# Reordering the per-step ScalarE and VectorE schedules: channel-norm pass split in two, the two reciprocals separated

A Trainium2 kernel in raw Bass, reviewed for correctness before it was run.

## The reference

~~~python
import numpy as np
import jax
import jax.numpy as jnp
def _softmax(x, axis=-1):
    return jax.nn.softmax(x, axis=axis)
def _gelu(x):
    return jax.nn.gelu(x, approximate=True)
def _silu(x):
    return jax.nn.silu(x)
def _sigmoid(x):
    return jax.nn.sigmoid(x)
def _layernorm(x, axis=-1, eps=1e-5):
    m = jnp.mean(x, axis=axis, keepdims=True)
    v = jnp.var(x, axis=axis, keepdims=True)
    return (x - m) / jnp.sqrt(v + eps)
def _scatter_add(tgt, idx, src, axis=0):
    return tgt.at[idx].add(src)
def _segment_sum(src, seg, n):
    return jax.ops.segment_sum(src, seg, n)
kernel_name = 'mk_metaformer_d1_conv_nhwc96_1182cf'
def setup_inputs(seed: int = 0):
    np.random.seed(seed)
    _w = jnp.asarray
    def _rec_inputs():
        import jax
        import jax.numpy as jnp
        _gk = jax.random.key(seed)
        x = 0.0001108 + 1 * jax.random.normal(jax.random.fold_in(_gk, 1), (32, 112, 112, 96), jnp.float32)
        return x
    x = _rec_inputs()
    def _L0_conv_setup():
        import jax, jax.numpy as jnp
        import numpy as np
        CH = 96
        key = jax.random.key(seed)
        x = jax.random.normal(key, (32, 112, 112, CH), dtype=jnp.float32)
        base = jnp.array([[1.0, 0.0, -1.0], [0.0, 1.0, 0.0], [-1.0, 0.0, 1.0]], dtype=jnp.float32)
        kernel = jnp.tile(base[:, :, None, None], (1, 1, 1, CH))
        return {'x': x, 'kernel': kernel}
    _L0_conv_all = _L0_conv_setup()
    _L0_conv_in = {k: v for k, v in _L0_conv_all.items() if k in ('kernel', )}
    del _L0_conv_all
    def _L0_ffn_setup():
        import jax, jax.numpy as jnp
        import numpy as np
        def _float_quantize(x, exp_bits, man_bits):
            bias = 2 ** (exp_bits - 1) - 1
            _, e = jnp.frexp(x)
            e = e - 1
            e = jnp.maximum(e, 1 - bias)
            scale = jnp.exp2((e - man_bits).astype(x.dtype))
            q = jnp.round(x / scale) * scale
            max_val = jnp.asarray((2.0 - 2.0 ** (-man_bits)) * 2.0 ** bias, x.dtype)
            q = jnp.where(jnp.abs(q) > max_val, jnp.sign(q) * jnp.inf, q)
            return jnp.where(x == 0, jnp.zeros_like(x), q)
        EXP_MUL, MAN_MUL = (5, 2)
        EXP_ACC, MAN_ACC = (5, 10)
        q_mul = lambda x: _float_quantize(x, EXP_MUL, MAN_MUL)
        q_acc = lambda x: _float_quantize(x, EXP_ACC, MAN_ACC)
        def _qlinear(x, W, b):
            y = q_acc(jnp.einsum('bsk,nk->bsn', q_mul(x), q_mul(W)))
            return q_acc(y + q_mul(b))
        key = jax.random.key(seed)
        ks = jax.random.split(key, 5)
        n_embd, hidden = (96, 4 * 96)
        B, S = (16, 4096)
        s_in = 1.0 / np.sqrt(n_embd)
        s_h = 1.0 / np.sqrt(hidden)
        return {'x': jax.random.normal(ks[0], (B, S, n_embd), jnp.float32), 'W1': jax.random.normal(ks[1], (hidden, n_embd), jnp.float32) * s_in, 'b1': jax.random.normal(ks[2], (hidden,), jnp.float32) * s_in, 'W2': jax.random.normal(ks[3], (n_embd, hidden), jnp.float32) * s_h, 'b2': jax.random.normal(ks[4], (n_embd,), jnp.float32) * s_h}
    _L0_ffn_all = _L0_ffn_setup()
    _L0_ffn_in = {k: v for k, v in _L0_ffn_all.items() if k in ('W1', 'b1', 'W2', 'b2', )}
    del _L0_ffn_all
    return {
        "x": x,
        "L0_conv_kernel": _L0_conv_in["kernel"],
        "L0_ffn_W1": _L0_ffn_in["W1"],
        "L0_ffn_b1": _L0_ffn_in["b1"],
        "L0_ffn_W2": _L0_ffn_in["W2"],
        "L0_ffn_b2": _L0_ffn_in["b2"],
    }
def reference(x, L0_conv_kernel, L0_ffn_W1, L0_ffn_b1, L0_ffn_W2, L0_ffn_b2):
    import jax
    import jax.numpy as jnp
    def _L0_conv_ref(x, kernel):
        import jax, jax.numpy as jnp
        import numpy as np
        CH = 96
        y = jax.lax.conv_general_dilated(x, kernel, window_strides=(1, 1), padding='SAME', dimension_numbers=('NHWC', 'HWIO', 'NHWC'), feature_group_count=CH)
        return y + x
    def _L0_ffn_ref(x, W1, b1, W2, b2):
        import jax, jax.numpy as jnp
        import numpy as np
        def _float_quantize(x, exp_bits, man_bits):
            bias = 2 ** (exp_bits - 1) - 1
            _, e = jnp.frexp(x)
            e = e - 1
            e = jnp.maximum(e, 1 - bias)
            scale = jnp.exp2((e - man_bits).astype(x.dtype))
            q = jnp.round(x / scale) * scale
            max_val = jnp.asarray((2.0 - 2.0 ** (-man_bits)) * 2.0 ** bias, x.dtype)
            q = jnp.where(jnp.abs(q) > max_val, jnp.sign(q) * jnp.inf, q)
            return jnp.where(x == 0, jnp.zeros_like(x), q)
        EXP_MUL, MAN_MUL = (5, 2)
        EXP_ACC, MAN_ACC = (5, 10)
        q_mul = lambda x: _float_quantize(x, EXP_MUL, MAN_MUL)
        q_acc = lambda x: _float_quantize(x, EXP_ACC, MAN_ACC)
        def _qlinear(x, W, b):
            y = q_acc(jnp.einsum('bsk,nk->bsn', q_mul(x), q_mul(W)))
            return q_acc(y + q_mul(b))
        h = jax.nn.relu(_qlinear(x, W1, b1))
        y = _qlinear(h, W2, b2)
        return y
    def _gn(v, G=32, eps=1e-5):
        B_, H_, W_, C_ = v.shape
        g = v.reshape(B_, H_, W_, G, C_ // G)
        m = jnp.mean(g, axis=(1, 2, 4), keepdims=True)
        s = jnp.var(g, axis=(1, 2, 4), keepdims=True)
        return ((g - m) / jnp.sqrt(s + eps)).reshape(v.shape)
    def _ln_c(v, eps=1e-6):
        m = jnp.mean(v, axis=-1, keepdims=True)
        s = jnp.var(v, axis=-1, keepdims=True)
        return (v - m) / jnp.sqrt(s + eps)
    def _ln_t(v, eps=1e-5):
        m = jnp.mean(v, axis=-1, keepdims=True)
        s = jnp.var(v, axis=-1, keepdims=True)
        return (v - m) / jnp.sqrt(s + eps)
    def _to_tokens(v):
        B_, H_, W_, C_ = v.shape
        return v.reshape(B_, H_ * W_, C_)
    def _from_tokens(t, like):
        return t.reshape(like.shape)
    x = x + _L0_conv_ref(_ln_c(x), L0_conv_kernel)
    t = _to_tokens(x)
    t = t + _L0_ffn_ref(_ln_t(t), L0_ffn_W1, L0_ffn_b1, L0_ffn_W2, L0_ffn_b2)
    x = _from_tokens(t, x)
    return x
_drawn_inputs = setup_inputs
def setup_inputs(seed=0):
    import zlib
    import numpy as np
    out = dict(_drawn_inputs(seed))
    spreads = {}
    factors = {'L0_ffn_b2': 4.08}
    for name, (base, spread) in spreads.items():
        noise = np.random.default_rng([zlib.crc32(name.encode()), seed]).standard_normal(out[name].shape)
        drawn = base * np.exp(spread * noise) if base else spread * noise
        out[name] = jnp.asarray(drawn.astype(out[name].dtype))
    for name, factor in factors.items():
        out[name] = (out[name] * factor).astype(out[name].dtype)
    return out
~~~

## The kernel before

This version passed the check below.

~~~python
from contextlib import ExitStack
import concourse.bass as bass
from concourse import mybir
F32 = mybir.dt.float32
F16 = mybir.dt.float16
BF16 = mybir.dt.bfloat16
F8 = mybir.dt.float8e5
I16 = mybir.dt.int16
U16 = mybir.dt.uint16
ALU = mybir.AluOpType
ACT = mybir.ActivationFunctionType
DY = 3
DX = 3
PAIR = 2
CG = 1
TAPS = PAIR * DX
IMGS = 2
CW = 8
HALF = CW // 2
BAND_RING = 3
NORM_RING = 2
FFN_RING = 7
ACT_COLS = 5
EPS_C = 1e-6
EPS_T = 1e-5
ROUND8 = 2.0 ** 31
def metaformer(nc, x, conv_kernel, w1, b1, w2, b2, bands, out):
    B, H, W, C = x.shape
    HID = w1.shape[0]
    P = 128
    J = HID // P
    CHUNKS = W // CW
    UNIT = IMGS * CHUNKS
    GROUPS = C // PAIR
    NB = C * DX
    TOK = CW * H
    assert W % CW == 0 and C % PAIR == 0 and HID % P == 0 and HALF * H <= 512 and PAIR * IMGS * W <= 512
    assert B % IMGS == 0 and 2 * GROUPS % BAND_RING == 0
    assert 2 * UNIT % NORM_RING == 0 and 2 * UNIT % FFN_RING == 0
    with ExitStack() as ctx:
        def sb(name, shape, dt):
            return ctx.enter_context(nc.sbuf_tensor(name, shape, dt))
        def ps(name, shape, dt=F32):
            return ctx.enter_context(nc.psum_tensor(name, shape, dt))
        def sem(name):
            return ctx.enter_context(nc.semaphore(name))
        images = sb("images", [H, 2, IMGS, C, W], F32)
        xf = sb("xf", [P, FFN_RING, CW, C], F32)
        xn = sb("xn", [H, NORM_RING, CW, C], F32)
        band_ring = sb("band_ring", [H, BAND_RING, TAPS, H], F32)
        hid = sb("hid", [P, 2, J * TOK + P - H], F16)
        xt = sb("xt", [P, 2, TOK // 2], U16)
        xq = sb("xq", [H, 2, HALF, P], BF16)
        y = sb("y", [H, 2, CW, C], F16)
        w1t = sb("w1t", [C, HID], F16)
        w2t = sb("w2t", [P, J, C], F16)
        b1q = sb("b1q", [P, J], F32)
        b2q = sb("b2q", [H, C], F16)
        ident = sb("ident", [P, P], BF16)
        stats = sb("stats", [H, 2, 2, CW, 3], F32)
        std = sb("std", [H, 2, 2, CW], F32)
        rstd = sb("rstd", [H, 2, CW], F32)
        neg_mean = sb("neg_mean", [H, 2, CW], F32)
        eps = sb("eps", [H, 2], F32)
        conv_ps = ps("conv_ps", [P, 2, 512])
        hid_ps = ps("hid_ps", [P, 2, 2, 512])
        xt_ps = ps("xt_ps", [P, 1024], BF16)
        y_ps = ps("y_ps", [P, 512])
        rstd_t = xt_ps[0:H, 512:512 + 2 * CW].bitcast(F32)
        xq_8 = xq[:, :, :, :].bitcast(F8).rearrange("p b v (c o) -> p b v c o", o=2)
        xt_8 = xt[:, :, :].bitcast(F8).rearrange("p b (v h o) -> p b v o h", v=HALF, o=2)
        STAGED_FROM = UNIT
        QUARTERS = 4
        QGROUPS = GROUPS // QUARTERS
        QB = NB // QUARTERS
        band_stage = images[:, 1, :, :, :].rearrange("p i c w -> p (i c w)")[:, 0:2 * QB * H] \
            .rearrange("p (s g n h) -> p s g n h", s=2, g=QGROUPS, h=H)
        xf_flat = xf[:, :, :, :].rearrange("p r w c -> p (r w c)")
        free = [0]
        def staged(parts, n):
            a = xf_flat[0:parts, free[0]:free[0] + n]
            free[0] += n
            assert free[0] <= FFN_RING * CW * C
            return a
        ones = staged(H, 2 * H)
        PARTS = 3
        part_rows = [slice(32 * k, 32 * k + DY) for k in range(PARTS)]
        KP = 32 * (PARTS - 1) + DY
        shift = staged(KP, H).bitcast(BF16)
        is_centre = staged(KP, 1)
        taps_in = staged(KP, NB)
        taps = staged(KP, NB)
        part = staged(KP, NB).bitcast(BF16)[:, 0:NB]
        taps_16 = staged(KP, NB).bitcast(BF16)[:, 0:NB]
        w1f = staged(P, J * C).rearrange("p (j c) -> p j c", j=J)
        w2f = staged(C, HID)
        w_16 = staged(P, HID).bitcast(BF16)[:, 0:HID]
        w_8 = staged(P, HID).bitcast(F8)[:, 0:HID]
        b1_in = staged(P, J)
        b1_8 = staged(P, J).bitcast(F8)[:, 0:J]
        b2_in = staged(H, C)
        b2_8 = staged(H, C).bitcast(F8)[:, 0:C]
        SETUP_COLS = 4
        SETUPS = H // SETUP_COLS
        STEP_SETUPS = 5
        band_ps = [bank[0:H, 0:SETUP_COLS * QB] for bank in (conv_ps[:, 0], conv_ps[:, 1], y_ps)]
        w1_in, w2_in, small_in, taps_sem = sem("w1_in"), sem("w2_in"), sem("small_in"), sem("taps_in")
        consts = sem("consts")
        prep = sem("prep")
        w_mm, w_copied = sem("w_mm"), sem("w_copied")
        band_mm = sem("band_mm")
        band_col = [sem("band_col_dve"), sem("band_col_act")]
        bands_out = [sem(f"bands_out{i}") for i in range(QUARTERS)]
        xn_in = [sem(f"xn_in{i}") for i in range(NORM_RING)]
        xf_in = [sem(f"xf_in{i}") for i in range(FFN_RING)]
        x_out = [sem(f"x_out{i}") for i in range(FFN_RING)]
        band_in = [sem(f"band_in{i}") for i in range(BAND_RING)]
        conv_mm, conv_saved, with_conv = sem("conv_mm"), sem("conv_saved"), sem("with_conv")
        stats_done, std_done, rstd_done, neg_done = sem("stats_done"), sem("std_done"), sem("rstd_done"), sem("neg_done")
        normed = [sem("normed_act"), sem("normed_dve")]
        xq_done, xt_mm, xt_copied = sem("xq_done"), sem("xt_mm"), sem("xt_copied")
        hid_mm, hid_cast, hid_biased, hid_quant = sem("hid_mm"), sem("hid_cast"), sem("hid_biased"), sem("hid_quant")
        y_mm, y_cast, y_biased, summed = sem("y_mm"), sem("y_cast"), sem("y_biased"), sem("summed")
        LOOP = 2 * UNIT
        FFN_AT = UNIT
        CONV_AT = -2
        NORM_AT = -UNIT - 2
        LOOP_AT = FFN_AT + 4
        TOTAL = B * CHUNKS
        LAST = max(0, (TOTAL + NORM_AT - 2 - LOOP_AT) // LOOP)
        END = FFN_AT + TOTAL + 4
        def ffn_in(t):
            return 0 <= t - FFN_AT < TOTAL
        def norm_in(t):
            return 0 <= t - NORM_AT < TOTAL
        def conv_channels(t):
            m, k = divmod(t - CONV_AT, UNIT)
            return range(C * k // UNIT, C * (k + 1) // UNIT) if 0 <= m < B // IMGS else range(0)
        def saved_in(t, lo, hi):
            return [ch // PAIR for ch in conv_channels(t)[lo:hi] if ch % PAIR == PAIR - 1]
        def wait(eng, s, n):
            if not (isinstance(n, int) and n <= 0):
                eng.wait_ge(s, n)
        def chunk_at(e):
            k = e % CHUNKS
            return (e // UNIT) % 2, e // CHUNKS % IMGS, slice(CW * k, CW * k + CW)
        def dma_count(r, e, ring, per=LOOP):
            return (per // ring) * 16 * r + 16 * (e // ring + 1)
        def setups(c, t):
            n = STEP_SETUPS * (t - NORM_AT)
            return range(n, min(n + STEP_SETUPS, QUARTERS * SETUPS)) if c == t and n >= 0 else range(0)
        def run(eng, step):
            for c in range(NORM_AT - 1, LOOP_AT):
                step(0, c, c)
            if LAST:
                with eng.Fori(0, LAST) as r:
                    for c in range(LOOP_AT, LOOP_AT + LOOP):
                        step(r, c, c)
            for c in range(LOOP_AT, END - LOOP * LAST):
                step(LAST, c, LOOP * LAST + c)
        with nc.Block() as block:
            @block.gpsimd
            def _(pool):
                for i, v in enumerate((EPS_T, EPS_C)):
                    op = pool.memset(eps[:, i:i + 1], v)
                op.then_inc(consts, 1)
                pool.memset(ones, 1.0).then_inc(consts, 1)
                pool.memset(ident[:, :], 1.0).then_inc(consts, 1)
                pool.memset(shift, 0.0).then_inc(consts, 1)
                pool.memset(taps_16, 0.0).then_inc(consts, 1)
                pool.wait_ge(consts, 5)
                for k, rows in enumerate(part_rows):
                    if k:
                        pool.wait_ge(consts, 5 + 2 * k)
                    pool.affine_select(out=shift[rows, :], in_=ones[rows, :], pattern=[[1, 2 * H]],
                                       compare_op=ALU.is_equal, fill=0.0, base=-(H - 2),
                                       channel_multiplier=-1).then_inc(consts, 1)
                    pool.affine_select(out=is_centre[rows, :], in_=ones[rows, 0:1], pattern=[[1, 1]],
                                       compare_op=ALU.is_equal, fill=0.0, base=1,
                                       channel_multiplier=-1).then_inc(consts, 1)
                pool.wait_ge(consts, 11)
                pool.affine_select(out=ident[:, :], in_=ident[:, :], pattern=[[1, P]], compare_op=ALU.is_equal,
                                   fill=0.0, base=0, channel_multiplier=-1).then_inc(consts, 1)
                pool.memset(xq[:, :, :, C:P], 0.0).then_inc(consts, 1)
                pool.memset(hid[:, :, J * TOK:], 0.0).then_inc(consts, 1)
                def add_conv(r, c):
                    e = c + 2 - FFN_AT
                    b, i, cols = chunk_at(e)
                    if e % UNIT == 0:
                        wait(pool, conv_saved, GROUPS * (2 * r + e // UNIT + 1))
                    pool.wait_ge(xf_in[e % FFN_RING], dma_count(r, e, FFN_RING))
                    x2 = xf[0:H, e % FFN_RING]
                    pool.tensor_tensor(x2, x2, images[:, b, i, :, cols].rearrange("p c w -> p w c"),
                                       ALU.add).then_inc(with_conv, 1)
                def add_ffn(r, c, t):
                    e = c - 3 - FFN_AT
                    if norm_in(t - 1):
                        wait(pool, normed[1], LOOP * r + c - NORM_AT)
                    wait(pool, y_biased, LOOP * r + e + 1)
                    res = xf[0:H, e % FFN_RING]
                    pool.tensor_tensor(res, res, y[:, e % 2], ALU.add).then_inc(summed, CW)
                def step(r, c, t):
                    if ffn_in(t - 3):
                        add_ffn(r, c, t)
                    if ffn_in(t + 2):
                        add_conv(r, c)
                run(pool, step)
            @block.sync
            def _(sp):
                for rows in part_rows:
                    sp.dma_start(taps_in[rows, :].rearrange("p (d c) -> p d c", d=DX),
                                 conv_kernel.rearrange("y x i c -> y x (i c)")).then_inc(taps_sem, 16)
                sp.dma_start(w1f, w1.rearrange("(j p) c -> p j c", p=P)).then_inc(w1_in, 16)
                with nc.allow_non_contiguous_dma(reason="384 biases, once"):
                    sp.dma_start(b1_in[:, :], b1.rearrange("(j p) -> p j", p=P)).then_inc(small_in, 16)
                sp.dma_start(b2_in, b2.rearrange("(a c) -> a c", a=1).broadcast_to([H, C])).then_inc(small_in, 16)
                sp.dma_start(w2f, w2).then_inc(w2_in, 16)
                def chunk_of(dram, r, e):
                    n, cols = e // CHUNKS, chunk_at(e)[2]
                    if isinstance(r, int):
                        return dram[2 * IMGS * r + n, :, cols, :]
                    return dram[bass.ds(2 * IMGS * r + n, 1), :, cols, :].rearrange("b h w c -> (b h) w c")
                def step(r, c, t):
                    if norm_in(t + 1):
                        e = c + 1 - NORM_AT
                        for s in normed:
                            wait(sp, s, LOOP * r + e - NORM_RING + 1)
                        sp.dma_start(xn[:, e % NORM_RING], chunk_of(x, r, e)).then_inc(xn_in[e % NORM_RING], 16)
                    if ffn_in(t + 3):
                        e = c + 3 - FFN_AT
                        wait(sp, x_out[e % FFN_RING], dma_count(r, e - FFN_RING, FFN_RING))
                    if ffn_in(t - 3):
                        e = c - 3 - FFN_AT
                        wait(sp, summed, CW * (LOOP * r + e + 1))
                        sp.dma_start(chunk_of(out, r, e), xf[0:H, e % FFN_RING]).then_inc(x_out[e % FFN_RING], 16)
                    if ffn_in(t + 3):
                        e = c + 3 - FFN_AT
                        sp.dma_start(xf[0:H, e % FFN_RING], chunk_of(x, r, e)).then_inc(xf_in[e % FFN_RING], 16)
                    for ch in conv_channels(t + 1):
                        if ch % PAIR == 0:
                            n = GROUPS * ((c + 1 - CONV_AT) // UNIT) + ch // PAIR
                            wait(sp, conv_mm, 2 * GROUPS * r + n - BAND_RING + 1)
                            sp.dma_start(band_ring[:, n % BAND_RING], bands[ch // PAIR]) \
                                .then_inc(band_in[n % BAND_RING], 16)
                done = {(SETUPS * (q + 1) - 1) // STEP_SETUPS + NORM_AT: q for q in range(QUARTERS)}
                for c in range(NORM_AT - 1, LOOP_AT):
                    if c == CONV_AT - 1:
                        for s in bands_out:
                            sp.wait_ge(s, 16)
                    step(0, c, c)
                    if c in done:
                        q = done[c]
                        for s in band_col:
                            sp.wait_ge(s, SETUPS // 2 * (q + 1))
                        sp.dma_start(bands[QGROUPS * q:QGROUPS * (q + 1)].rearrange("g h n k -> h g n k"),
                                     band_stage[:, q % 2]).then_inc(bands_out[q], 16)
                if LAST:
                    with sp.Fori(0, LAST) as r:
                        for c in range(LOOP_AT, LOOP_AT + LOOP):
                            step(r, c, c)
                for c in range(LOOP_AT, END - LOOP * LAST):
                    step(LAST, c, LOOP * LAST + c)
                for i in range(FFN_RING):
                    sp.wait_ge(x_out[i], dma_count(0, TOTAL - 1 - (TOTAL - 1 - i) % FFN_RING, FFN_RING))
            @block.tensor
            def _(pe):
                pe.wait_ge(consts, 14)
                pe.wait_ge(prep, 2)
                for j in range(J):
                    mm = pe.matmul(hid_ps[0:C, 0, 0, P * j:P * j + P], w_16[:, C * j:C * j + C], ident[:, :],
                                   start=True, stop=True)
                mm.then_inc(w_mm, 1)
                pe.wait_ge(prep, 4)
                for j in range(J):
                    mm = pe.matmul(hid_ps[:, 1, 0, C * j:C * j + C], w_16[0:C, P * j:P * j + P], ident[0:C, 0:C],
                                   start=True, stop=True)
                mm.then_inc(w_mm, 1)
                pe.wait_ge(prep, 31)
                pe.wait_ge(w_copied, 2)
                def build(n):
                    q, i = divmod(n, SETUPS)
                    if n >= 3:
                        pe.wait_ge(band_col[(n - 3) % 2], (n - 3) // 2 + 1)
                    for a in range(SETUP_COLS):
                        h = SETUP_COLS * i + a
                        mm = pe.matmul(band_ps[n % 3][:, QB * a:QB * (a + 1)], shift[:, H - 1 - h:2 * H - 1 - h],
                                       taps_16[:, QB * q:QB * (q + 1)], start=True, stop=True)
                    mm.then_inc(band_mm, 1)
                def to_channels(r, c):
                    e = c - FFN_AT
                    wait(pe, xq_done, LOOP * r + e + 1)
                    wait(pe, xt_copied, LOOP * r + e)
                    for v in range(HALF):
                        mm = pe.matmul(xt_ps[:, H * v:H * v + H], xq[:, c % 2, v, :], ident[0:H, 0:H],
                                       start=True, stop=True, is_transpose=True)
                    mm.then_inc(xt_mm, 1)
                def ffn1_free(r, c, j):
                    if j == 0:
                        wait(pe, xt_copied, LOOP * r + c - FFN_AT + 1)
                    wait(pe, hid_cast, J * (LOOP * r + c - FFN_AT) + max(0, j - 1))
                def ffn1(r, c, j):
                    k = (J * (c - FFN_AT) + j) % 2
                    for u in range(2):
                        mm = pe.matmul(hid_ps[:, k, u, 0:HALF * H], w1t[:, P * j:P * j + P],
                                       xt_8[0:C, c % 2, HALF // 2 * u:HALF // 2 * (u + 1)], start=True, stop=True)
                    mm.then_inc(hid_mm, 1)
                def ffn2(r, c, u):
                    n = 2 * (LOOP * r + c - FFN_AT) + u
                    if u == 0:
                        wait(pe, hid_quant, LOOP * r + c - FFN_AT + 1)
                    wait(pe, y_cast, n)
                    for w in range(HALF):
                        tok = (HALF * u + w) * H
                        for j in range(J):
                            mm = pe.matmul(y_ps[:, C * w:C * w + C], hid[:, c % 2, TOK * j + tok:TOK * j + tok + P],
                                           w2t[:, j, :], start=(j == 0), stop=(j == J - 1))
                    mm.then_inc(y_mm, 1)
                def conv(r, c, t, ch, next_waits):
                    m = (c - CONV_AT) // UNIT
                    g, i = divmod(ch, PAIR)
                    n = GROUPS * m + g
                    if i == 0:
                        if g == 0:
                            if t == CONV_AT:
                                for s in band_col:
                                    pe.wait_ge(s, QUARTERS * SETUPS // 2)
                            for s in normed:
                                wait(pe, s, LOOP * r + UNIT * (m + 1))
                        wait(pe, conv_saved, 2 * GROUPS * r + n - 1)
                        pe.wait_ge(band_in[n % BAND_RING], dma_count(r, n, BAND_RING, 2 * GROUPS))
                    dst = conv_ps[0:H, n % 2, IMGS * W * i:IMGS * W * (i + 1)].rearrange("p (m w) -> p m w", m=IMGS)
                    for dx in (1, 0, 2):
                        if dx == 2 and next_waits:
                            next_waits()
                        lo, hi = max(0, 1 - dx), min(W, W + 1 - dx)
                        mm = pe.matmul(dst[:, :, lo:hi], band_ring[:, n % BAND_RING, PAIR * dx + i, :],
                                       images[:, m % 2, :, ch, lo + dx - 1:hi + dx - 1], start=(dx == 1),
                                       stop=(dx == 2), skip_group_check=True)
                    if i == PAIR - 1:
                        mm.then_inc(conv_mm, 1)
                def convs(r, c, t, lo, hi, next_waits=None):
                    chans = conv_channels(t)[lo:hi]
                    for ch in chans:
                        conv(r, c, t, ch, next_waits if ch == chans[-1] else None)
                    if next_waits and not len(chans):
                        next_waits()
                def step(r, c, t):
                    now, before = ffn_in(t), ffn_in(t - 1)
                    for n in setups(c, t):
                        build(n)
                    if now:
                        to_channels(r, c)
                    convs(r, c, t, 0, 1, (lambda: ffn1_free(r, c, 0)) if now else None)
                    if now:
                        ffn1(r, c, 0)
                        ffn1(r, c, 1)
                    convs(r, c, t, 1, 3, (lambda: ffn1_free(r, c, 2)) if now else None)
                    if now:
                        ffn1(r, c, 2)
                    if before:
                        ffn2(r, c - 1, 0)
                    convs(r, c, t, 3, C)
                    if before:
                        ffn2(r, c - 1, 1)
                run(pe, step)
            @block.scalar
            def _(act):
                act.wait_ge(w_mm, 1)
                nc.scalar.activation(w1t[:, :], hid_ps[0:C, 0, 0, 0:HID], ACT.Identity).then_inc(w_copied, 1)
                act.wait_ge(w_mm, 2)
                nc.scalar.activation(w2t[:, :, :], hid_ps[:, 1, 0, 0:J * C].rearrange("p (j c) -> p j c", j=J),
                                     ACT.Identity).then_inc(w_copied, 1)
                def build(n):
                    q, i = divmod(n, SETUPS)
                    act.wait_ge(band_mm, n + 1)
                    if q >= 2 and i == 1:
                        act.wait_ge(bands_out[q - 2], 16)
                    nc.scalar.activation(band_stage[:, q % 2, :, :, SETUP_COLS * i:SETUP_COLS * (i + 1)],
                                         band_ps[n % 3].rearrange("p (h g n) -> p g n h", h=SETUP_COLS, n=TAPS),
                                         ACT.Identity).then_inc(band_col[1], 1)
                def copy_xt(r, c):
                    e = c - FFN_AT
                    wait(act, xt_mm, LOOP * r + e + 1)
                    nc.scalar.activation(xt[:, c % 2], xt_ps[:, 0:TOK // 2].bitcast(U16),
                                         ACT.Identity).then_inc(xt_copied, 1)
                def cast_hid(r, c, j):
                    k = (J * (c - FFN_AT) + j) % 2
                    wait(act, hid_mm, J * (LOOP * r + c - FFN_AT) + j + 1)
                    if j == 0:
                        wait(act, y_mm, 2 * (LOOP * r + c - FFN_AT) - 2)
                    nc.scalar.activation(hid[:, c % 2, TOK * j:TOK * (j + 1)].rearrange("p (u n) -> p u n", u=2),
                                         hid_ps[:, k, :, 0:HALF * H], ACT.Identity).then_inc(hid_cast, 1)
                def cast_y(r, c, u):
                    n = 2 * (LOOP * r + c - FFN_AT) + u
                    wait(act, y_mm, n + 1)
                    if u == 0:
                        wait(act, summed, CW * (LOOP * r + c - FFN_AT - 1))
                    nc.scalar.activation(y[:, c % 2, HALF * u:HALF * u + HALF, :],
                                         y_ps[0:H, 0:HALF * C].rearrange("p (w c) -> p w c", c=C),
                                         ACT.Identity).then_inc(y_cast, 1)
                def normalise(r, c):
                    e = c - NORM_AT
                    b, i, cols = chunk_at(e)
                    wait(act, neg_done, LOOP * r + e + 1)
                    wait(act, with_conv, LOOP * r + e - LOOP + 1)
                    if e == STAGED_FROM:
                        for s in bands_out:
                            act.wait_ge(s, 16)
                    for w in range(ACT_COLS):
                        op = nc.scalar.activation(images[:, b, i, :, cols.start + w], xn[:, e % NORM_RING, w, :],
                                                  ACT.Identity, bias=neg_mean[:, c % 2, w:w + 1],
                                                  scale=rstd[:, c % 2, w:w + 1])
                    op.then_inc(normed[0], 1)
                def save_conv(r, c, t, lo, hi):
                    m = (c - CONV_AT) // UNIT
                    for g in saved_in(t, lo, hi):
                        n = GROUPS * m + g
                        wait(act, conv_mm, 2 * GROUPS * r + n + 1)
                        nc.scalar.activation(
                            images[:, m % 2, :, PAIR * g:PAIR * (g + 1), :].rearrange("p i c w -> p c i w"),
                            conv_ps[0:H, n % 2, 0:PAIR * IMGS * W].rearrange("p (c i w) -> p c i w", c=PAIR,
                                                                             i=IMGS),
                            ACT.Identity).then_inc(conv_saved, 1)
                def deviation(r, c, t):
                    wait(act, stats_done, LOOP * r + c - NORM_AT + 1)
                    for i, there in enumerate((ffn_in(t + 1), norm_in(t))):
                        if there:
                            op = nc.scalar.activation(std[:, c % 2, i, :], stats[:, c % 2, i, :, 2], ACT.Sqrt,
                                                      bias=eps[:, i:i + 1], scale=1.0 / C)
                    op.then_inc(std_done, 1)
                def step(r, c, t):
                    now, before, norm = ffn_in(t), ffn_in(t - 1), norm_in(t)
                    for n in setups(c, t):
                        if n % 2:
                            build(n)
                    if ffn_in(t + 1) or norm:
                        deviation(r, c, t)
                    if now:
                        copy_xt(r, c)
                    save_conv(r, c - 1, t - 1, 3, C)
                    if now:
                        cast_hid(r, c, 0)
                    save_conv(r, c, t, 0, 1)
                    if now:
                        cast_hid(r, c, 1)
                    save_conv(r, c, t, 1, 3)
                    if before:
                        cast_y(r, c - 1, 0)
                    if now:
                        cast_hid(r, c, 2)
                    if norm:
                        normalise(r, c)
                    if before:
                        cast_y(r, c - 1, 1)
                run(act, step)
            @block.vector
            def _(dve):
                dve.wait_ge(w1_in, 16)
                dve.tensor_copy(w_8[:, 0:J * C], w1f.rearrange("p j c -> p (j c)"),
                                saturate=False).then_inc(prep, 1)
                dve.wait_ge(prep, 1)
                dve.tensor_copy(w_16[:, 0:J * C], w_8[:, 0:J * C]).then_inc(prep, 1)
                dve.wait_ge(w_mm, 1)
                dve.wait_ge(w2_in, 16)
                dve.tensor_copy(w_8[0:C, :], w2f, saturate=False).then_inc(prep, 1)
                dve.wait_ge(prep, 3)
                dve.tensor_copy(w_16[0:C, :], w_8[0:C, :]).then_inc(prep, 1)
                dve.wait_ge(taps_sem, 16 * PARTS)
                dve.wait_ge(consts, 14)
                for rows in part_rows:
                    tv = taps[rows, :].rearrange("p (g d i) -> p d g i", d=DX, i=PAIR)
                    ti = taps_in[rows, :].rearrange("p (d g i) -> p d g i", d=DX, i=PAIR)
                    lo = GROUPS // 2
                    for d in range(DX):
                        for half in range(2):
                            gs = slice(lo * half, lo * (half + 1))
                            if d == 1:
                                op = dve.tensor_scalar(tv[:, d, gs], ti[:, d, gs], is_centre[rows, :], None, ALU.add)
                            else:
                                op = dve.tensor_copy(tv[:, d, gs], ti[:, d, gs])
                            op.then_inc(prep, 1)
                steps = 4 + 2 * DX * PARTS
                for k in range(PARTS):
                    dve.wait_ge(prep, steps)
                    for rows in part_rows[k:]:
                        dst = taps_16 if rows is part_rows[k] else part
                        dve.tensor_copy(dst[rows, :], taps[rows, :]).then_inc(prep, 1)
                        steps += 1
                    dve.wait_ge(prep, steps)
                    for rows in part_rows[k + 1:]:
                        dve.tensor_tensor(taps[rows, :], taps[rows, :], part[rows, :], ALU.subtract).then_inc(prep, 1)
                        steps += 1
                dve.wait_ge(small_in, 32)
                dve.tensor_copy(b1_8[:, :], b1_in[:, :], saturate=False).then_inc(prep, 1)
                dve.tensor_copy(b2_8, b2_in, saturate=False).then_inc(prep, 1)
                dve.wait_ge(prep, 33)
                dve.tensor_copy(b1q[:, :], b1_8[:, :]).then_inc(prep, 1)
                dve.tensor_copy(b2q[:, :], b2_8).then_inc(prep, 1)
                def build(n):
                    q, i = divmod(n, SETUPS)
                    dve.wait_ge(band_mm, n + 1)
                    if q >= 2 and i == 0:
                        dve.wait_ge(bands_out[q - 2], 16)
                    dve.tensor_copy(band_stage[:, q % 2, :, :, SETUP_COLS * i:SETUP_COLS * (i + 1)],
                                    band_ps[n % 3].rearrange("p (h g n) -> p g n h", h=SETUP_COLS, n=TAPS)) \
                        .then_inc(band_col[0], 1)
                def add_bias(r, c, j):
                    n = J * (LOOP * r + c - FFN_AT) + j
                    wait(dve, hid_cast, n + 1)
                    part_j = hid[:, c % 2, TOK * j:TOK * (j + 1)]
                    dve.tensor_scalar(part_j, part_j, b1q[:, j:j + 1], None, ALU.add).then_inc(hid_biased, 1)
                def quantise(r, c):
                    n = LOOP * r + c - FFN_AT
                    wait(dve, hid_biased, J * n + J)
                    bits = hid[:, c % 2, 0:J * TOK]
                    dve.tensor_scalar(bits.bitcast(U16), bits.bitcast(I16), ROUND8, -ROUND8, ALU.add,
                                      ALU.add).then_inc(hid_quant, 1)
                def moments(i, c, src):
                    for w in range(0, CW, 2):
                        op = dve.bn_stats(stats[:, c % 2, i, w:w + 2, :].rearrange("p w s -> p (w s)"),
                                          src[:, w:w + 2, :].rearrange("p w c -> p c w"))
                    return op
                def statistics(r, c, t):
                    if norm_in(t):
                        e = c - NORM_AT
                        wait(dve, normed[0], LOOP * r + e - 1)
                        wait(dve, normed[1], LOOP * r + e - 1)
                        dve.wait_ge(xn_in[e % NORM_RING], dma_count(r, e, NORM_RING))
                        op = moments(1, c, xn[:, e % NORM_RING])
                    if ffn_in(t + 1):
                        e = c + 1 - FFN_AT
                        wait(dve, with_conv, LOOP * r + e + 1)
                        wait(dve, xq_done, LOOP * r + e - 1)
                        op = moments(0, c, xf[0:H, e % FFN_RING])
                    op.then_inc(stats_done, 1)
                def add_y_bias(r, c):
                    wait(dve, y_cast, 2 * (LOOP * r + c - FFN_AT) + 2)
                    dve.tensor_tensor(y[:, c % 2], y[:, c % 2], b2q[:, :].unsqueeze(1).broadcast_to([H, CW, C]),
                                      ALU.add).then_inc(y_biased, 1)
                def invert(r, c, t):
                    k = LOOP * r + c - NORM_AT
                    if ffn_in(t + 1):
                        wait(dve, xt_copied, LOOP * r + c - FFN_AT + 1 if ffn_in(t) else 0)
                    wait(dve, std_done, k + 1)
                    if ffn_in(t + 1):
                        op = dve.reciprocal(rstd_t, std[:, c % 2, 0])
                    if norm_in(t):
                        op = dve.reciprocal(rstd[:, c % 2], std[:, c % 2, 1])
                    op.then_inc(rstd_done, 1)
                    dve.wait_ge(rstd_done, k + 1)
                    if norm_in(t):
                        dve.scalar_tensor_tensor(out=neg_mean[:, c % 2, :], in0=stats[:, c % 2, 1, :, 1], scalar=-1.0,
                                                 in1=rstd[:, c % 2], op0=ALU.mult, op1=ALU.mult) \
                            .then_inc(neg_done, 1)
                def scale(r, c):
                    e = c - FFN_AT
                    for w in range(CW):
                        op = dve.scalar_tensor_tensor(
                            out=xq_8[:, c % 2, w // 2, 0:C, w % 2], in0=xf[0:H, e % FFN_RING, w, :],
                            scalar=stats[:, (c - 1) % 2, 0, w, 1:2], in1=rstd_t[:, w:w + 1].broadcast_to([H, C]),
                            op0=ALU.subtract, op1=ALU.mult, saturate=False)
                    op.then_inc(xq_done, 1)
                def normalise(r, c):
                    e = c - NORM_AT
                    b, i, cols = chunk_at(e)
                    wait(dve, with_conv, LOOP * r + e - LOOP + 1)
                    if e == STAGED_FROM:
                        for s in bands_out:
                            dve.wait_ge(s, 16)
                    for w in range(ACT_COLS, CW):
                        op = dve.tensor_scalar(images[:, b, i, :, cols.start + w], xn[:, e % NORM_RING, w, :],
                                               stats[:, c % 2, 1, w, 1:2], rstd[:, c % 2, w:w + 1],
                                               ALU.subtract, ALU.mult)
                    op.then_inc(normed[1], 1)
                def step(r, c, t):
                    now, before, after, norm = ffn_in(t), ffn_in(t - 1), ffn_in(t + 1), norm_in(t)
                    if after or norm:
                        statistics(r, c, t)
                    for n in setups(c, t):
                        if n % 2 == 0:
                            build(n)
                    if now:
                        scale(r, c)
                    if before:
                        for j in range(J):
                            add_bias(r, c - 1, j)
                        quantise(r, c - 1)
                    if after or norm:
                        invert(r, c, t)
                    if ffn_in(t - 2):
                        add_y_bias(r, c - 2)
                    if norm:
                        normalise(r, c)
                run(dve, step)
_INS = ["x", "L0_conv_kernel", "L0_ffn_W1", "L0_ffn_b1", "L0_ffn_W2", "L0_ffn_b2"]
def kernel(**inputs):
    import numpy as np
    import concourse.bacc as bacc
    from concourse.bass_utils import run_bass_kernel_spmd
    nc = bacc.Bacc("TRN2", target_bir_lowering=False, num_devices=1,
                   dynamic_dma_scratch_size=1024)
    arrays, args = {}, []
    for name in _INS:
        a = np.ascontiguousarray(inputs[name])
        arrays[f"in_{name}"] = a
        args.append(nc.dram_tensor(f"in_{name}", a.shape, mybir.dt.from_np(a.dtype), kind="ExternalInput").ap())
    H, C = inputs["x"].shape[1], inputs["x"].shape[3]
    bands = nc.dram_tensor("bands", (C // CG // 2, H, TAPS * CG, H), F32, kind="Internal").ap()
    out = nc.dram_tensor("out", inputs["x"].shape, F32, kind="ExternalOutput").ap()
    metaformer(nc, *args, bands, out)
    r = run_bass_kernel_spmd(nc, [arrays], core_ids=[0])
    return r.results[0]["out"]
~~~

## The change

The change shortens the dependency chains inside a step. VectorE now inverts the channel-norm deviation right after `scale`, before the bias adds, while the token-norm reciprocal stays later as `invert_t` under its own semaphore `rstd_t_done`. ScalarE uses the earlier result: it normalises the first `ACT_FIRST` columns right after `copy_xt` and the other three later. `cast_hid` of the last hidden block moves ahead of `cast_y`, to match the order in which TensorE produces them.

~~~diff
--- before.py
+++ after.py
@@ -20,8 +20,9 @@
 BAND_RING = 3
 NORM_RING = 2
 FFN_RING = 7
 ACT_COLS = 5
+ACT_FIRST = 2
 EPS_C = 1e-6
 EPS_T = 1e-5
 ROUND8 = 2.0 ** 31
 def metaformer(nc, x, conv_kernel, w1, b1, w2, b2, bands, out):
@@ -116,8 +117,9 @@
         x_out = [sem(f"x_out{i}") for i in range(FFN_RING)]
         band_in = [sem(f"band_in{i}") for i in range(BAND_RING)]
         conv_mm, conv_saved, with_conv = sem("conv_mm"), sem("conv_saved"), sem("with_conv")
         stats_done, std_done, rstd_done, neg_done = sem("stats_done"), sem("std_done"), sem("rstd_done"), sem("neg_done")
+        rstd_t_done = sem("rstd_t_done")
         normed = [sem("normed_act"), sem("normed_dve")]
         xq_done, xt_mm, xt_copied = sem("xq_done"), sem("xt_mm"), sem("xt_copied")
         hid_mm, hid_cast, hid_biased, hid_quant = sem("hid_mm"), sem("hid_cast"), sem("hid_biased"), sem("hid_quant")
         y_mm, y_cast, y_biased, summed = sem("y_mm"), sem("y_cast"), sem("y_biased"), sem("summed")
@@ -397,21 +399,23 @@
                         wait(act, summed, CW * (LOOP * r + c - FFN_AT - 1))
                     nc.scalar.activation(y[:, c % 2, HALF * u:HALF * u + HALF, :],
                                          y_ps[0:H, 0:HALF * C].rearrange("p (w c) -> p w c", c=C),
                                          ACT.Identity).then_inc(y_cast, 1)
-                def normalise(r, c):
+                def normalise(r, c, lo, hi):
                     e = c - NORM_AT
                     b, i, cols = chunk_at(e)
-                    wait(act, neg_done, LOOP * r + e + 1)
-                    wait(act, with_conv, LOOP * r + e - LOOP + 1)
-                    if e == STAGED_FROM:
-                        for s in bands_out:
-                            act.wait_ge(s, 16)
-                    for w in range(ACT_COLS):
+                    if lo == 0:
+                        wait(act, neg_done, LOOP * r + e + 1)
+                        wait(act, with_conv, LOOP * r + e - LOOP + 1)
+                        if e == STAGED_FROM:
+                            for s in bands_out:
+                                act.wait_ge(s, 16)
+                    for w in range(lo, hi):
                         op = nc.scalar.activation(images[:, b, i, :, cols.start + w], xn[:, e % NORM_RING, w, :],
                                                   ACT.Identity, bias=neg_mean[:, c % 2, w:w + 1],
                                                   scale=rstd[:, c % 2, w:w + 1])
-                    op.then_inc(normed[0], 1)
+                    if hi == ACT_COLS:
+                        op.then_inc(normed[0], 1)
                 def save_conv(r, c, t, lo, hi):
                     m = (c - CONV_AT) // UNIT
                     for g in saved_in(t, lo, hi):
                         n = GROUPS * m + g
@@ -436,21 +440,23 @@
                     if ffn_in(t + 1) or norm:
                         deviation(r, c, t)
                     if now:
                         copy_xt(r, c)
+                    if norm:
+                        normalise(r, c, 0, ACT_FIRST)
                     save_conv(r, c - 1, t - 1, 3, C)
                     if now:
                         cast_hid(r, c, 0)
                     save_conv(r, c, t, 0, 1)
                     if now:
                         cast_hid(r, c, 1)
                     save_conv(r, c, t, 1, 3)
+                    if now:
+                        cast_hid(r, c, 2)
                     if before:
                         cast_y(r, c - 1, 0)
-                    if now:
-                        cast_hid(r, c, 2)
                     if norm:
-                        normalise(r, c)
+                        normalise(r, c, ACT_FIRST, ACT_COLS)
                     if before:
                         cast_y(r, c - 1, 1)
                 run(act, step)
             @block.vector
@@ -536,25 +542,22 @@
                 def add_y_bias(r, c):
                     wait(dve, y_cast, 2 * (LOOP * r + c - FFN_AT) + 2)
                     dve.tensor_tensor(y[:, c % 2], y[:, c % 2], b2q[:, :].unsqueeze(1).broadcast_to([H, CW, C]),
                                       ALU.add).then_inc(y_biased, 1)
-                def invert(r, c, t):
+                def invert_c(r, c):
                     k = LOOP * r + c - NORM_AT
-                    if ffn_in(t + 1):
-                        wait(dve, xt_copied, LOOP * r + c - FFN_AT + 1 if ffn_in(t) else 0)
                     wait(dve, std_done, k + 1)
-                    if ffn_in(t + 1):
-                        op = dve.reciprocal(rstd_t, std[:, c % 2, 0])
-                    if norm_in(t):
-                        op = dve.reciprocal(rstd[:, c % 2], std[:, c % 2, 1])
-                    op.then_inc(rstd_done, 1)
+                    dve.reciprocal(rstd[:, c % 2], std[:, c % 2, 1]).then_inc(rstd_done, 1)
                     dve.wait_ge(rstd_done, k + 1)
-                    if norm_in(t):
-                        dve.scalar_tensor_tensor(out=neg_mean[:, c % 2, :], in0=stats[:, c % 2, 1, :, 1], scalar=-1.0,
-                                                 in1=rstd[:, c % 2], op0=ALU.mult, op1=ALU.mult) \
-                            .then_inc(neg_done, 1)
+                    dve.scalar_tensor_tensor(out=neg_mean[:, c % 2, :], in0=stats[:, c % 2, 1, :, 1], scalar=-1.0,
+                                             in1=rstd[:, c % 2], op0=ALU.mult, op1=ALU.mult).then_inc(neg_done, 1)
+                def invert_t(r, c, t):
+                    wait(dve, xt_copied, LOOP * r + c - FFN_AT + 1 if ffn_in(t) else 0)
+                    wait(dve, std_done, LOOP * r + c - NORM_AT + 1)
+                    dve.reciprocal(rstd_t, std[:, c % 2, 0]).then_inc(rstd_t_done, 1)
                 def scale(r, c):
                     e = c - FFN_AT
+                    wait(dve, rstd_t_done, LOOP * r + e + 1)
                     for w in range(CW):
                         op = dve.scalar_tensor_tensor(
                             out=xq_8[:, c % 2, w // 2, 0:C, w % 2], in0=xf[0:H, e % FFN_RING, w, :],
                             scalar=stats[:, (c - 1) % 2, 0, w, 1:2], in1=rstd_t[:, w:w + 1].broadcast_to([H, C]),
@@ -580,14 +583,16 @@
                         if n % 2 == 0:
                             build(n)
                     if now:
                         scale(r, c)
+                    if norm:
+                        invert_c(r, c)
                     if before:
                         for j in range(J):
                             add_bias(r, c - 1, j)
                         quantise(r, c - 1)
-                    if after or norm:
-                        invert(r, c, t)
+                    if after:
+                        invert_t(r, c, t)
                     if ffn_in(t - 2):
                         add_y_bias(r, c - 2)
                     if norm:
                         normalise(r, c)
~~~

## The check

The check is the build for the chip, then a run in the instruction-level simulator with its race detector on. The run must end, and the outputs must be finite and agree with the reference within bounds. The ways it can end:

A. it passes
B. a data race: two accesses to the same memory (SBUF, PSUM or DRAM) that nothing orders, a PSUM bank conflict among them
C. a semaphore race: a wait that different increments can meet, or an increment or clear that is not ordered with a wait and can change what the wait sees
D. deadlock or hang: instructions wait on each other for ever, whether the build finds the cycle, the simulator stops, or the run times out
E. NaN or inf turns up in an output or on the way
F. wrong values: finite, but they differ from the reference by more than the check allows
G. a read of memory that was never written or still holds another tile's data, or an access out of bounds
H. the build refuses the kernel: no space, an operand or instruction that the hardware rules do not allow, or a check of the builder such as low-precision accumulation
I. the chip stops the program with an error

## The review, before the run

Derived numbers: UNIT = 28, LOOP = 56, FFN_AT = 28, CONV_AT = -2, NORM_AT = -30, GROUPS = 48.

**Checked and safe**

- `rstd_done` now rises only in `invert_c`, once per norm step from t = -30. The wait for `k + 1` matches the count.
- `rstd_t_done` first rises at t = 27. `scale` at t = 28 waits for 1, and the two advance together through the `Fori` and the tail.
- `std_done` still rises once per step while `after or norm` holds, so both invert functions wait for the right number.
- `std` slot reuse: `deviation(c+2)` needs `stats_done` of c+2. That follows `scale(c+1)`, which has waited for `rstd_t_done`.
- `rstd`, `neg_mean` and channel-half `stats` slot reuse: `statistics(c+2)` waits for both `normed` counts of step c before any of these is overwritten.
- The `xt_ps` bank shared with `rstd_t`: `invert_t` waits for `xt_copied` of step c. The next transposes wait for `xq_done`, after the last read of `rstd_t`.
- `normed[0]` still rises once per chunk, on the last op of the second part, so the `xn` ring is guarded as before.
- Moving `cast_hid(r, c, 2)` before `cast_y(r, c - 1, 0)` agrees with TensorE, which issues `ffn1(r, c, 2)` before `ffn2(r, c - 1, 0)`. The `hid_cast` order is unchanged.
- At e = 28 the first part waits for `bands_out`. The 112 builds end at t = -8, so this wait can be met.
- Numerics, shapes and dtypes are unchanged, and one more semaphore fits.

**Least trusted place: first-part `normalise` ahead of the late `save_conv` on ScalarE**

The ScalarE step now issues `normalise(r, c, 0, ACT_FIRST)` before `save_conv(r, c - 1, t - 1, 3, C)`. The first part carries `wait(act, with_conv, LOOP * r + e - LOOP + 1)`. This wait protects the reuse of an `images` half: chunk e may be written only after `add_conv` has read chunk e - 56.

Take t = 26, r = 0:

- ScalarE has e = 26 + 30 = 56, so it waits for `with_conv >= 56 - 56 + 1 = 1`. This is the first step at which the wait is positive and emitted.
- Only GpSimd's `add_conv` raises `with_conv`. Its first call is also at t = 26, where `e = c + 2 - FFN_AT = 0`. As `e % UNIT == 0`, it first waits for `conv_saved >= GROUPS * (0 + 0 + 1) = 48`.
- The last conv step of image pair 0 is t = 25, with k = 27 and channels 96·27//28 = 92 to 95. During step 25, `save_conv(r, c, t, 1, 3)` saves channel 93, which is group 46, bringing `conv_saved` to 47.
- Channel 95, group 47, is in the `[3:]` slice. ScalarE saves it in step 26 by `save_conv(r, c - 1, t - 1, 3, C)`, which now stands behind the blocked wait.

So ScalarE waits for `with_conv` 1, GpSimd waits for `conv_saved` 48, and the 48th increment belongs to ScalarE's own later instruction. No other engine raises either semaphore.

VectorE then stops in its own `normalise` on `with_conv`. TensorE stops at channel 2 of the next pair (n = 49), which needs `conv_saved` 48.

In the old order the late `save_conv` came before `normalise`, so the 48th save preceded the wait. The same cycle would return at every UNIT boundary, but t = 26 is already fatal and lies in the unrolled prologue.

Before t = 26 the `with_conv` wait is skipped because its count is not positive. The moved writes go to the other `images` half from the one the convolution uses, so no race should be reported first.

Chances: A 2%, B 2%, C 1%, D 93%, E 0.5%, F 0.5%, G 0.5%, H 0.5%, I 0%.

Forecast: D

## The result

The version deadlocked.

~~~text
DeadlockException: Deadlock detected!
simulate(): machine quiescent with 17 timeline(s) still parked — deadlock:
  core 0 I-1417: parked on SemWait { wait: SyncWait { sync_type: semaphore, id: 142, ant_name: Some("normed_act"), wait_mode: sem_ge_imm, wait_value: Some(57), wait_reg: None }, receive_overhead_ns: 0 }
  core 0 I-15387: parked on SemWait { wait: SyncWait { sync_type: semaphore, id: 136, ant_name: Some("with_conv"), wait_mode: sem_ge_imm, wait_value: Some(1), wait_reg: None }, receive_overhead_ns: 8 }
  core 0 I-15388: parked on DeviceAcquire { device: Engine { engine: Activation, component: WAIT_STAGE }, role: OTHER, parts: DeviceParts { mask: 65535, mode: 0 } }
  core 0 I-15390: parked on DeviceAcquire { device: Engine { engine: Activation, component: WAIT_STAGE }, role: OTHER, parts: DeviceParts { mask: 65535, mode: 0 } }
  core 0 I-15392: parked on DeviceAcquire { device: Engine { engine: Activation, component: WAIT_STAGE }, role: OTHER, parts: DeviceParts { mask: 65535, mode: 0 } }
  core 0 I-15393: parked on DeviceAcquire { device: Engine { engine: Activation, component: WAIT_STAGE }, role: OTHER, parts: DeviceParts { mask: 65535, mode: 0 } }
  core 0 I-15394: parked on DeviceAcquire { device: Engine { engine: Activation, component: WAIT_STAGE }, role: OTHER, parts: DeviceParts { mask: 65535, mode: 0 } }
  core 0 I-15395: parked on DeviceAcquire { device: Engine { engine: Activation, component: WAIT_STAGE }, role: OTHER, parts: DeviceParts { mask: 65535, mode: 0 } }
  core 0 I-15397: parked on DeviceAcquire { device: Engine { engine: Activation, component: WAIT_STAGE }, role: OTHER, parts: DeviceParts { mask: 65535, mode: 0 } }
  core 0 I-15398: parked on DeviceAcquire { device: Engine { engine: Activation, component: WAIT_STAGE }, role: OTHER, parts: DeviceParts { mask: 65535, mode: 0 } }
  core 0 I-21855: parked on SemWait { wait: SyncWait { sync_type: semaphore, id: 136, ant_name: Some("with_conv"), wait_mode: sem_ge_imm, wait_value: Some(1), wait_reg: None }, receive_overhead_ns: 7 }
  core 0 I-21856: parked on DeviceAcquire { device: Engine { engine: DVE, component: WAIT_STAGE }, role: OTHER, parts: DeviceParts { mask: 65535, mode: 0 } }
  core 0 I-21857: parked on DeviceAcquire { device: Engine { engine: DVE, component: WAIT_STAGE }, role: OTHER, parts: DeviceParts { mask: 65535, mode: 0 } }
  core 0 I-21860: parked on DeviceAcquire { device: Engine { engine: DVE, component: WAIT_STAGE }, role: OTHER, parts: DeviceParts { mask: 65535, mode: 0 } }
[cut]
~~~

## The repair

A later version passed the same check. Against the failing version:

~~~diff
--- before.py
+++ after.py
@@ -441,9 +441,9 @@
                         deviation(r, c, t)
                     if now:
                         copy_xt(r, c)
+                    save_conv(r, c - 1, t - 1, 3, C)
                     if norm:
                         normalise(r, c, 0, ACT_FIRST)
-                    save_conv(r, c - 1, t - 1, 3, C)
                     if now:
                         cast_hid(r, c, 0)
                     save_conv(r, c, t, 0, 1)
@@ -556,7 +556,6 @@
                     dve.reciprocal(rstd_t, std[:, c % 2, 0]).then_inc(rstd_t_done, 1)
                 def scale(r, c):
                     e = c - FFN_AT
-                    wait(dve, rstd_t_done, LOOP * r + e + 1)
                     for w in range(CW):
                         op = dve.scalar_tensor_tensor(
                             out=xq_8[:, c % 2, w // 2, 0:C, w % 2], in0=xf[0:H, e % FFN_RING, w, :],
@@ -577,6 +576,8 @@
                     op.then_inc(normed[1], 1)
                 def step(r, c, t):
                     now, before, after, norm = ffn_in(t), ffn_in(t - 1), ffn_in(t + 1), norm_in(t)
+                    if now:
+                        wait(dve, rstd_t_done, LOOP * r + c - FFN_AT + 1)
                     if after or norm:
                         statistics(r, c, t)
                     for n in setups(c, t):
~~~

## Which parts matter

Each of these was run through the same check:

- only the part of the repair at lines 444 to 446 (from `if norm:`) of the failing version: passed the check
- only the part of the repair at lines 559 to 559 (from `wait(dve, rstd_t_done, LOOP * r + e + 1)`) of the failing version: deadlocked, as before
- only the part of the repair at lines 580 to 580 (from `if after or norm:`) of the failing version: deadlocked, as before

## Why

**The fault.** The change puts the first part (two of five columns) of the ScalarE channel normalisation ahead of a conv save that GpSimd needs:

`normalise(r, c, 0, ACT_FIRST)`
`save_conv(r, c - 1, t - 1, 3, C)`

The first call carries `wait(act, with_conv, LOOP * r + e - LOOP + 1)`, since `lo == 0`.

**Numbers.** UNIT = 28, LOOP = 56, FFN_AT = 28, CONV_AT = -2, NORM_AT = -30. At t = 25, `conv_channels` gives 96·27//28 = 92 up to 95. Channel 93 completes group 46 and is saved within step 25, which brings `conv_saved` to 47. Channel 95 completes group 47. It lies in the `[3:]` slice, so ScalarE saves it only in step 26, by `save_conv(r, c - 1, t - 1, 3, C)`.

**Code order at t = 26.**

- ScalarE: `deviation`, then `normalise` with e = 56, which waits for `with_conv` >= 1. After it comes `save_conv`, which would make the 48th increment of `conv_saved`. For e <= 55 the count is not positive and `wait` emits nothing, so this is the first step at which that wait can block.
- GpSimd: its first `add_conv` also falls at t = 26, with e = 0. It waits for `conv_saved` >= 48, then adds, then raises `with_conv` to 1.

ScalarE waits for GpSimd. GpSimd waits for an increment that stands behind ScalarE's own blocked wait.

**The message.** Two entries are parked on `with_conv` at 1. Their instruction numbers adjoin entries parked in the Activation and DVE wait stages, which fits ScalarE's `normalise` and VectorE's own `normalise` in step 26. The entry on `normed_act` at 57 fits `sync` in step 27, where e = 58 and the wait is e - 1. That count needs chunk 56, whose ScalarE part never finishes. VectorE and `sync` are victims, since neither holds the missing save. The list is cut, so GpSimd's wait on `conv_saved` is counted from the code and not read from the tool.

**The repair.** Moving `save_conv(r, c - 1, t - 1, 3, C)` back above the first `normalise` removes the cycle. That part alone passed. It is a cure: the save depends on `conv_mm`, and TensorE issues group 47 within step 25. `conv_saved` therefore reaches 48, GpSimd raises `with_conv`, and the unchanged wait on the reuse of `images` is met.

The other two parts move the `rstd_t_done` wait out of `scale` to the top of the VectorE step. Each alone still deadlocked. They have nothing to do with this fault: the wait first appears at t = 28 in either place, after the stuck step. What they are for is not settled. The part that passed kept the wait inside `scale`, so the check does not need the move.

The evidence also does not show whether the cycle would return at later unit boundaries; the counts say it would at t = 54, where `with_conv` 29 needs `conv_saved` 96 (not run).

## On a chip

Yes, a chip would be expected to hang as well (not run on one): the Trainium skill's PSUM page says the ScalarE, VectorE and GpSimdE queues are strict FIFO, so the save cannot pass the blocked wait. Its page on debugging hangs lists an unsatisfiable set of semaphore waits as a cause, and says an execute that outlives its timeout comes back as `NRT_TIMEOUT` or as status 1204.

## The review in hindsight

The review was right, and named the cycle, the step and the counts. The deciding step was to take the moved wait to the first trip where its count is positive: "ScalarE has e = 26 + 30 = 56, so it waits for `with_conv >= 56 - 56 + 1 = 1`". It then followed `with_conv` to its only producer, and that producer's wait on `conv_saved` 48 back to the save which now stands behind the wait on the same engine.

It also foresaw VectorE stopping on `with_conv`, which the tool shows. The forecast TensorE stop at n = 49 agrees with the code, but does not appear in the printed part of the list. The review did not mention the `sync` stop on `normed_act`, which is a consequence and not a cause. The argument for t = 26 holds. One remark beside it is too wide: the cycle would not return "at every UNIT boundary", because by the counts no chunk is left to normalise at the last two, t = 418 and t = 446.

## What to carry to other kernels

When work carrying a semaphore wait is moved earlier in one engine's stream, list the instructions it now precedes and ask whether the awaited increment depends, through another engine, on any of them. Evaluate the wait at the first trip where its count becomes positive: here 56 chunks passed with the wait absent, and it blocked on its first appearance. Work deferred across a step boundary, such as the previous step's last save, is one kind to look for.
